# A change to a kernel

A Trainium2 kernel in raw Bass. Each change is traced through the code before it is run; then its result is given, and at the end why.

## The inputs

From the reference program:

~~~python
kernel_name = 'mk_perceiver_d1_seqx_r2_ca53b5'
~~~

The reference program's inputs, by name, type and shape:

~~~text
x: float32 [8, 64, 512]
ctx_1024: float32 [8, 1601, 512]
mask_BxS2_ik0: int32 [8, 1601]
L0_xattn_q_w: float32 [512, 512]
L0_xattn_q_b: float32 [512]
L0_xattn_k_w: float32 [512, 512]
L0_xattn_k_b: float32 [512]
L0_xattn_v_w: float32 [512, 512]
L0_xattn_v_b: float32 [512]
L0_attn_W_q: float32 [512, 512]
L0_ffn_gate_w: float32 [512, 8]
L0_ffn_gate_b: float32 [8]
L0_ffn_w1: float32 [8, 512, 2048]
L0_ffn_b1: float32 [8, 2048]
L0_ffn_w2: float32 [8, 2048, 512]
L0_ffn_b2: float32 [8, 512]
~~~

## The kernel

This version passes the check below. Parts that the changes do not touch are left out, as marked.

~~~python
from contextlib import ExitStack
import concourse.bass as bass
from concourse import mybir
ALU = mybir.AluOpType
ACT = mybir.ActivationFunctionType
AX = mybir.AxisListType
F32 = mybir.dt.float32
F32R = mybir.dt.float32r
BF16 = mybir.dt.bfloat16
I32 = mybir.dt.int32
U32 = mybir.dt.uint32
P = 128
BANK = 512
B, S, D = 8, 64, 512
# ... lines 15 to 17 left out
C = D // P
LK = 1601
HD = 32
HPC = P // HD
KT = -(-LK // P)
KP = KT * P
KC = 400
NKC = 4
LKP = LK + LK % 2
CC = KP // NKC
E, F = 8, 2048
LASTE = E - 1
NP = F // 512
FC = 4
# ... lines 32 to 37 left out
HI, LO_TAIL, LO_MAIN = slice(0, SLOTS), slice(P + HALF, P + HALF + TAIL), slice(2 * P, 3 * P)
SCALE = float(HD) ** -0.5
EPS = 1e-5
BK = 96
B_HI, B_LO, B_HI2 = slice(0, E), slice(32, 32 + E), slice(64, 64 + E)
LOWEST = -3.0e38
def steps_of(last):
    steps = []
    for h in range(2):
        v = [("v", h, j) for j in range((KT + 1) // 2)]
        k = [] if h and last else [("k", 1 - h, j) for j in range(2 * NKC)]
        s = [[("s", 4 * h + 2 * i + rt, j) for j in (2 * u, 2 * u + 1) for rt in range(2)]
             for i in range(2) for u in range(2)]
        e = [("e", 4 * h + r, 0) for r in range(4)]
        t, w = [("t", 2 * h, 0)], [("w", 2 * h, 0), ("w", 2 * h + 1, 0)]
# ... lines 53 to 70 stand in the diff
EARLY_B = 2 * EARLY
MINE = slice(0, EARLY * P)
STEPS = [steps_of(False), steps_of(True)]
ITEMS = [[s for s in steps if s[0] in "vskanq"] for steps in STEPS]
KV = [[s for s in items if s[0] in "kv"] for items in ITEMS]
NW = len(ITEMS[0])
NKV = len(KV[0])
FIRST_K = 2 * NKC
FIRST_C, REST_C = slice(0, C // 2), slice(C // 2, C)
NPT = 2 * (KT + 1)
PTD = 3
TPH = KT // 2 + 1
# ... lines 83 to 85 left out
COPIED = [n for n in FILLED if n[:4] == "turn" or n[0] == "q" or n == "b1"]
COPIED.insert(COPIED.index("turn1_3"), "turn1_3a")
def filled(name):
# ... lines 89 to 101 stand in the diff
    return slice(KC * k, KC * (k + 1) if k < NKC - 1 else LKP)
def wide(bank, k):
    return bank[:, 0:keys(k).stop - KC * k]
def spare(step):
    return step[0] == "v"
RING = [[s for s in items if not spare(s)] for items in ITEMS]
def value_parts(vv, j, n):
# ... lines 109 to 122 stand in the diff
def layer(nc, x, ctxT, mask, qwT, kwT, vwT, wqT, bias3, v_b, gate_w, gate_b, w1, b1, w2, b2, out):
    with ExitStack() as top:
        def sem(name):
            return top.enter_context(nc.semaphore(name))
        def sb(stack, name, shape, dt):
            return stack.enter_context(nc.sbuf_tensor(name, shape, dt))
        x_rows = nc.dram_tensor("x_rows", (E * CAP, D), F32).ap()
# ... lines 130 to 138 stand in the diff
        biasT = sb(top, "biasT", [P, 3 * C], F32)
        stat = sb(top, "stat", [P, 64], F32)
        rsum = sb(top, "rsum", [P, B, 8], F32)
        rtok = sb(top, "rtok", [P, TT, 16], F32)
        xs = sb(top, "xs", [P, TT, D], F32)
        hn = sb(top, "hn", [P, TT, D], F32)
        with ExitStack() as m:
            kw = [sb(m, f"kw_{n}", [P, C, D], F32R) for n in ("hi", "lo")]
            vw = [sb(m, f"vw_{n}", [P, C, D], F32R) for n in ("hi", "lo")]
            cx = [sb(m, f"cx_{n}", [P, C, KP], F32R) for n in ("hi", "lo")]
            kk = [sb(m, f"kk_{n}", [P, 2, LKP], F32R) for n in ("hi", "lo")]
            pr = sb(m, "pr", [P, 4, KP], F32)
# ... lines 151 to 158 stand in the diff
                vv = sb(m2, "vv", [P, KT, 2, 2, 2, 2 * HD], F32R)
                pt = sb(m2, "pt", [P, PTD, 2, 2, 2, P], F32R)
            qw_hi = sb(m, "qw_hi", [P, C, D], F32R)
# ... lines 162 to 190 left out
            before = sb(m, "before", [P, P], BF16)
# ... lines 192 to 224 left out
            xg = sb(m, "xg", [P, C, 2, SLOTS], F32R)
            pick = sb(m, "pick", [P, TT, SLOTS], F32R)
            put = sb(m, "put", [P, ST, T], F32R)
# ... lines 228 to 233 stand in the diff
        ld_kw = [sem(f"k_weight_half_loaded{h}") for h in range(2)]
        ld_kw0, ld_c0 = sem("k_weight_first_rows_loaded"), sem("context_first_rows_loaded")
        kw0_hi, kw0_lo = sem("k_weight_first_rows_hi"), sem("k_weight_first_rows_lo")
# ... lines 237 to 252 left out
        w_full = sem("work_bank_full")
        kv_hi = sem("keys_values_hi")
        w_free = sem("work_bank_drained")
# ... lines 256 to 262 stand in the diff
        mask_done = sem("mask_ready")
        att_over = sem("attention_over")
        ld2 = [sem(f"late_load{i}") for i in range(6)]
# ... lines 266 to 289 left out
        y_main, y_low, y_sum = sem("output_rows_copied"), sem("output_low_lane_copied"), sem("output_tail_summed")
        y_stored, got = sem("output_rows_stored"), sem("output_rows_fetched")
        y_out = sem("expert_output_added")
# ... lines 293 to 300 stand in the diff
        block = top.enter_context(nc.Block())
        def own(eng, sem, value):
            eng.wait_ge(sem, value)
            if not isinstance(value, int):
                eng.nop(nofuse=True)
# ... lines 306 to 311 left out
        @block.sync
        def _(sp):
            def load_chunk(b, k, first=False):
                if not first:
                    own(sp, c_lo, NKC * b + k - 1)
# ... lines 317 to 319 left out
            def load_mask(b):
                src = mask[b:b + 1, :] if isinstance(b, int) else mask[bass.ds(b, 1), :]
                sp.dma_start(pr[:, 0, 0:LK].bitcast(I32), src.broadcast_to([P, LK])).then_inc(ld_mask, 16)
            sp.dma_start(brow[:], bias3).then_inc(ld_b, 16)
            def load_kw(h):
                cols = slice(h * D // 2, (h + 1) * D // 2)
                sp.wait_ge(kw0_lo, 1)
                sp.wait_ge(w_lo, 1)
                sp.dma_start(kwraw[:], kwT[:, cols].rearrange("(c p) n -> p c n", p=P)).then_inc(ld_kw[h], 16)
            for cs, kw_sem, c_sem in ((FIRST_C, ld_kw0, ld_c0), (REST_C, ld_kw[0], ld_raw[0])):
                rows = slice(cs.start * P, cs.stop * P)
# ... lines 331 to 356 left out
            sp.wait_ge(c_lo, NKC * B)
            sp.dma_start(wq2, wqT.rearrange("(c p) n -> p c n", p=P)).then_inc(ld2[1], 16)
            sp.wait_ge(w_free, count(LASTB, 1, ("v", 1, TPH - 1)))
# ... lines 360 to 415 left out
        def _(pool):
            pool.memset(ident[:], 0.0).then_inc(consts, 1)
# ... lines 418 to 423 left out
            pool.memset(pr[:, :, LKP:KP], 0.0).then_inc(consts, 1)
            pool.wait_ge(consts, 6)
            def ctx_lo(b, k):
                own(pool, c_hi, NKC * b + k + 1)
                sl = slice(k * CC, (k + 1) * CC)
                pool.tensor_tensor(cx[1][:, :, sl], raw[:, k % 2], cx[0][:, :, sl].bitcast(F32),
                                   ALU.subtract).then_inc(c_lo, 1)
            pool.wait_ge(c_lo, NKC)
            for b in range(1, B):
                for k in range(NKC):
                    ctx_lo(b, k)
                if b == B // 2:
                    pool.wait_ge(ld2[0], 16)
                    pool.wait_ge(ld_x, 16)
                    for t in range(TT):
                        pool.tensor_tensor(xs[:, t], xs[:, t], vb, ALU.add).then_inc(vb_done, 1)
            pool.wait_ge(c_lo, NKC * B)
# ... lines 441 to 450 left out
            pool.tensor_scalar(slot_id[HALF:P, :, 1], slot_id[HALF:P, :, 1], -float(HALF), None,
                               ALU.add).then_inc(zeroed, 1)
# ... lines 453 to 460 left out
            for t in range(EARLY):
                pool.wait_ge(x_hi, t + 1)
                pool.tensor_tensor(xn[1][:, t], hn[:, t], xn[0][:, t].bitcast(F32), ALU.subtract).then_inc(x_lo, 1)
# ... lines 464 to 482 left out
        def _(act):
            def copy(dst, src, signal):
                act.activation(dst, src, ACT.Copy).then_inc(signal, 1)
# ... lines 486 to 496 left out
            def kv_item(b, last, step):
                kind, h, j = step
                bank = bank_of(last, step)
                act.wait_ge(w_full, count(b, last, step))
# ... lines 501 to 516 left out
            first = slice(0, D // 2)
# ... lines 518 to 538 left out
            copy(qw_hi[:], qwraw[:], q_hi)
            for c in range(C):
                act.wait_ge(t_full, c + 2)
                copy(xnT[0][:, c], yb[c][:], t_out)
            first_keys(range(6, FIRST_K))
            act.wait_ge(ld_vw, 32)
            copy(vw[0][:].rearrange("p (a b) n -> p a b n", a=2), vwraw, w_hi)
            for c in range(C):
                act.wait_ge(t_full, C + 2 + c)
                act.activation(qT[:, c], yb[c][:], ACT.Identity, bias=biasT[:, c:c + 1]).then_inc(q_done, 1)
                if c == 1:
                    act.wait_ge(ld_kw[1], 16)
                    copy(kw[0][:, :, D // 2:D], kwraw[:], w_hi)
            def exponentials(b, r):
                act.wait_ge(nmx_done, 8 * b + r + 1)
                row = pr[:, r % 4, 0:LKP]
                total = rsum[:, b, r:r + 1] if isinstance(b, int) else rsum[:, bass.ds(b, 1), r]
                act.activation(row, row, ACT.Exp, bias=nmx[:, r:r + 1], accum_out=total).then_inc(exp_done, 1)
            def pt_item(b, j):
# ... lines 558 to 572 stand in the diff
                    kind, a, j = step
                    if kind in "kv":
                        kv_item(b, last, step)
                    if kind == "v" and a == 1 and j in LAST_READ and not last:
                        ctx_hi(b + 1, LAST_READ[j])
                    if kind == "e":
                        exponentials(b, a)
# ... lines 580 to 586 stand in the diff
                body(b)
            body(LASTB, True)
            act.wait_ge(pt_hi, NPT * B)
            act.sem_inc(att_over, 1)
            act.activation(stat[:, 60:61], ones[:, 0:1], ACT.Sqrt)
            def w1_part(ph, e, p, fresh=False):
# ... lines 593 to 596 left out
                copy(w1s[0][:, s], w1raw[:, s], w1_hi)
            def w2_part(ph, e, p, fresh=False):
# ... lines 599 to 602 left out
                copy(w2s[0][:, s], w2raw[:, s], w2_hi)
            def turned(k, t, bank):
                act.wait_ge(m_full, filled(f"turn{k}_{t}"))
                copy(hT[:, :, t * P:(t + 1) * P], bank[:].rearrange("p (c n) -> p c n", c=C), m_out)
            def early_query(m_):
                act.wait_ge(m_full, filled(f"q0_{m_}"))
                copy(gT[:, m_, MINE], work[m_ - 1][:, MINE], m_out)
# ... lines 610 to 664 left out
            def expert(ph, e, fresh=False, first=False, last=False):
                n = e + E * ph
                def low_part(p, f):
# ... lines 668 to 673 left out
                    act.activation(hf[:, f], work[f][:, SLOTS:2 * SLOTS], ACT.Identity, bias=bias).then_inc(h_part, 1)
# ... lines 675 to 714 left out
        def _(pe):
            PASSES = ((0, 0), (0, 1), (1, 0))
# ... lines 717 to 722 left out
            def plain(dst, lhs, rhs, n=C):
# ... lines 724 to 728 left out
            pe.transpose(pv[:, 0:3 * C], brow[:], ident[0:3 * C, 0:3 * C]).then_inc(t_full, 1)
# ... lines 730 to 735 left out
            def value_item(h, j, bank):
                for n in range(min(2, KT - 2 * j)):
                    kt = 2 * j + n
# ... lines 739 to 742 left out
            def score_pair(b, last, a, k):
# ... lines 744 to 746 left out
                pe.wait_ge(w_free, before_bank(b, last, both[1]))
                for i, j in PASSES:
                    for rt in range(2):
                        rows = slice(2 * HD * rt, 2 * HD * (rt + 1))
                        ins = pe.matmul(wide(work[bank_of(last, both[rt])], k), qbd[i][rows, cc, :],
                                        kk[j][rows, cc, keys(k)], start=(i, j) == (0, 0), stop=(i, j) == (1, 0))
                        if (i, j) == (1, 0):
                            ins.then_inc(w_full, 1)
            def turn_rows_of(t, bank):
                for c in range(C):
                    last = pe.transpose(bank[:, c * P:(c + 1) * P], qT[:, c, t * P:(t + 1) * P], ident[:])
                return last
            def turn_tile(t, bank):
                for c in range(C):
                    last = pe.transpose(bank[:, c * P:(c + 1) * P], hn[:, t, c * P:(c + 1) * P], ident[:])
                return last
            def early_query(m_, bank):
                return plain(bank[:, MINE], lambda c: wq2[:, c, m_ * P:(m_ + 1) * P], lambda c: hT[:, c, MINE])
            def item(b, last, step):
                kind, a, k = step
                bank = (ptp if spare(step) else work)[bank_of(last, step)]
                if kind == "s":
                    if a % 2 == 0:
                        score_pair(b, last, a, k)
                    return
                if not spare(step):
# ... lines 773 to 778 stand in the diff
                    value_item(a, k, bank)
                elif kind == "a":
                    pe.wait_ge(att_rows, 4 * EARLY_B)
                    turn_rows_of(k, bank).then_inc(w_full, 1)
                elif kind == "n":
                    pe.wait_ge(ln2, k + 1)
                    turn_tile(k, bank).then_inc(w_full, 1)
                elif kind == "q":
                    pe.wait_ge(ld2[1], 16)
                    for t in range(EARLY):
                        pe.wait_ge(w_free, count(b, last, ("n", 0, t)))
                        tokens = slice(t * P, (t + 1) * P)
                        ins = plain(bank[:, tokens], lambda c: wq2[:, c, k * P:(k + 1) * P], lambda c: hT[:, c, tokens])
                    ins.then_inc(w_full, 1)
            READY = {(0, 0): ((kw0_hi, w_hi), (c0_hi, c_hi)), (0, 1): ((c0_lo, c_lo),), (1, 0): ((kw0_lo, w_lo),)}
            for i, j in PASSES:
                for half, cs in enumerate((FIRST_C, REST_C)):
                    for ready in READY[i, j]:
                        pe.wait_ge(ready[half], 1)
                    for m in range(2):
                        for c in range(cs.start, cs.stop):
                            first, final = c == 0 and (i, j) == PASSES[0], c == C - 1 and (i, j) == PASSES[-1]
                            last = pe.matmul(work[m][:, 0:KC], kw[i][:, c, m * P:(m + 1) * P], cx[j][:, c, 0:KC],
                                             start=first, stop=final)
                            if final:
                                last.then_inc(w_full, 1)
            for j in range(2, 4):
                key_item(0, 0, j, work[j])
            for j in range(4, 6):
                pe.wait_ge(w_free, j - 3)
                key_item(0, 0, j, work[j % 4])
            pe.wait_ge(ln1, TT)
            pe.wait_ge(t_out, 1)
            for c in range(C):
                for t in range(TT):
                    last = pe.transpose(yb[c][:, t * P:(t + 1) * P], hn[:, t, c * P:(c + 1) * P], ident[:])
                last.then_inc(t_full, 1)
            for j in range(6, FIRST_K):
                pe.wait_ge(w_free, j - 3)
                key_item(0, 0, j, work[j % 4])
# ... lines 819 to 827 left out
            for m_ in range(1, C):
                products(yb[m_][:], lambda i, c: qw[i][:, c, m_ * P:(m_ + 1) * P],
                         lambda i, c: xnT[i][:, c]).then_inc(t_full, 1)
# ... lines 831 to 869 stand in the diff
                        weighted(b, last, step[1])
                    elif step[0] == "t":
                        for j in turns(step):
                            turn(b, last, j)
                    elif step[0] in "vskanq":
# ... lines 875 to 879 left out
            def self_scores(t, bank):
                plain(bank[:, 0:P], lambda c: hT[:, c, t * P:(t + 1) * P],
# ... lines 882 to 887 left out
            def logits(t):
                pe.wait_ge(m_out, copied(f"turn1_{t}"))
                bank = work[0] if t < EARLY else yb[1]
                return plain(bank[:, t * P:(t + 1) * P], lambda c: hT[:, c, t * P:(t + 1) * P], gate_columns)
            pe.wait_ge(w_free, count(LASTB, 1, ITEMS[1][-1]))
            early_query(1, work[0]).then_inc(m_full, 1)
            pe.wait_ge(pt_lo, NPT * B + PTD)
# ... lines 895 to 901 stand in the diff
            pe.wait_ge(ln2, TT)
            turn_tile(EARLY, yb[1]).then_inc(m_full, 1)
            pe.wait_ge(m_out, copied("q0_3"))
            for t in range(EARLY):
                self_scores(t, work[t])
# ... lines 907 to 910 left out
            for bank, ms in ((work[3], range(0, 2)), (work[0], range(2, C))):
                for m_ in ms:
                    last = plain(bank[:, m_ * P:(m_ + 1) * P], lambda c: wq2[:, c, m_ * P:(m_ + 1) * P],
# ... lines 914 to 1001 left out
            def last_scatter():
                def rows(t, st):
# ... lines 1004 to 1013 left out
                rows(0, 1).then_inc(y_put, 1)
                rows(1, 1).then_inc(y_put, 1)
                rows(TT - 1, 0)
                for t in range(2, TT):
                    rows(t, 1).then_inc(y_put, 1)
# ... lines 1019 to 1046 left out
            def second(ph, e, p):
# ... lines 1048 to 1057 left out
                for f in range(FC):
# ... lines 1059 to 1062 left out
                    begin, end = p == 0 and f == 0, p == NP - 1 and f == FC - 1
# ... lines 1064 to 1132 left out
        def _(dve):
            steps = [0]
            def step(ins):
                ins.then_inc(chain, 1)
                steps[0] += 1
            def join():
                dve.wait_ge(chain, steps[0])
# ... lines 1140 to 1145 left out
            def norm_weights(o, ts, meanwhile=()):
# ... lines 1147 to 1150 left out
                dve.tensor_scalar(v, mv[:, ts[0]:ts[-1] + 1, 1], EPS, None, ALU.add).then_inc(var_done, 1)
# ... lines 1152 to 1163 left out
            def normed(src, dst, signal, t):
                dve.tensor_scalar(dst[:, t], src[:, t], mv[:, t, 0:1], stat[:, 32 + t:33 + t],
                                  ALU.subtract, ALU.mult).then_inc(signal, 1)
# ... lines 1167 to 1174 left out
            def key_lo(h, j, bank):
# ... lines 1176 to 1178 left out
                dve.scalar_tensor_tensor(out=kk[1][:, m, sl], in0=wide(work[bank], k),
                                         scalar=biasT[:, col:col + 1], in1=kk[0][:, m, sl].bitcast(F32),
                                         op0=ALU.add, op1=ALU.subtract).then_inc(w_free, 1)
            def weight_lo(i, w, whole):
                dve.wait_ge(w_hi, i)
                dve.tensor_tensor(w[1], whole, w[0].bitcast(F32), ALU.subtract).then_inc(w_lo, 1)
            step(dve.memset(negmask[:, LK:LKP], LOWEST))
            first = slice(0, D // 2)
            for cs, kw_ready, kw_done, c_ready, c_done in ((FIRST_C, kw0_hi, kw0_lo, c0_hi, c0_lo),
                                                           (REST_C, w_hi, w_lo, c_hi, c_lo)):
                dve.wait_ge(kw_ready, 1)
                dve.tensor_tensor(kw[1][:, cs, first], kwraw[:, cs], kw[0][:, cs, first].bitcast(F32),
                                  ALU.subtract).then_inc(kw_done, 1)
                dve.wait_ge(c_ready, 1)
                dve.tensor_tensor(cx[1][:, cs, 0:CC], raw[:, 0, cs], cx[0][:, cs, 0:CC].bitcast(F32),
                                  ALU.subtract).then_inc(c_done, 1)
            def first_ctx_lo(k):
                dve.wait_ge(c_hi, k + 1)
                sl = slice(k * CC, (k + 1) * CC)
                dve.tensor_tensor(cx[1][:, :, sl], raw[:, k % 2], cx[0][:, :, sl].bitcast(F32),
                                  ALU.subtract).then_inc(c_lo, 1)
# ... lines 1200 to 1208 left out
            def query_blocks(b, h):
                def parts(a):
                    rows = slice(HD * a, HD * (a + 1))
                    cols = slice((a % 2) * S, (a % 2 + 1) * S)
# ... lines 1213 to 1218 left out
                for a in range(HPC):
                    src, (hi, lo) = parts(a)
                    dve.tensor_tensor(lo, src, hi.bitcast(F32), ALU.subtract).then_inc(qbd_done, 1)
# ... lines 1222 to 1239 left out
            def item(b, last, step):
                kind, a, k = step
                bank = (ptp if spare(step) else work)[bank_of(last, step)]
                if kind in "kv":
                    dve.wait_ge(kv_hi, NKV * b + FIRST_K + KV[last].index(step) + 1)
                if kind == "k":
                    key_lo(a, k, bank_of(last, step))
                elif kind == "v":
                    n = min(2, KT - 2 * k)
                    hi, lo = value_parts(vv, k, n)
                    src = by_pair(bank, n)
                    dve.tensor_tensor(lo[0], src[0], hi[0].bitcast(F32), ALU.subtract)
                    dve.tensor_tensor(lo[1], src[1], hi[1].bitcast(F32), ALU.subtract).then_inc(w_free, 1)
                elif kind == "a":
                    dve.wait_ge(w_full, count(b, last, step))
                    scaled(k, bank).then_inc(w_free, 1)
                elif kind == "n":
                    dve.wait_ge(w_full, count(b, last, step))
                    dve.tensor_copy(hT[:, :, k * P:(k + 1) * P], bank[:].rearrange("p (c n) -> p c n", c=C)
                                    ).then_inc(w_free, 1)
                elif kind == "q":
                    dve.wait_ge(w_full, count(b, last, step))
                    dve.tensor_copy(gT[:, k, MINE], bank[:, MINE]).then_inc(w_free, 1)
                elif kind == "s":
                    own(dve, w_full, count(b, last, step))
                    sl = keys(k)
                    dve.tensor_tensor_reduce(pr[:, a % 4, sl], wide(bank, k), negmask[:, sl], SCALE, LOWEST,
                                             ALU.add, ALU.max, smx[:, a, k:k + 1]).then_inc(w_free, 1)
                    if k == NKC - 1:
                        dve.wait_ge(w_free, count(b, last, step))
                        dve.tensor_reduce(nmx[:, a:a + 1], smx[:, a], AX.X, ALU.max,
                                          negate=True).then_inc(raw_nmx, 1)
                        own(dve, raw_nmx, 8 * b + a + 1)
# ... lines 1273 to 1291 stand in the diff
                    tok = slice(b * S, (b + 1) * S) if isinstance(b, int) else bass.ds(b * S, S)
                    ins = dve.tensor_tensor(qT[rows, g, tok], summed[rows, cols], summed[rows, low], ALU.add)
                ins.then_inc(att_rows, 1)
            def body(b, last=False):
                for step in STEPS[last]:
# ... lines 1297 to 1307 stand in the diff
                        dve.wait_ge(w_free, count(b, last, ("a", 0, j)))
                        dve.wait_ge(vb_done, TT)
                        residual(j)
                    if kind == "l":
                        norm_weights(2, range(EARLY))
                    if kind == "m":
                        normed(xs, hn, ln2, j)
                    if kind == "q":
                        row_weights(range(EARLY, TT))
                    if kind in "vskanq":
# ... lines 1318 to 1330 left out
            dve.tensor_tensor(qw_lo[:], qwraw[:], qw_hi[:].bitcast(F32), ALU.subtract).then_inc(q_lo, 1)
            for c in range(C):
                dve.wait_ge(t_out, c + 2)
                dve.tensor_tensor(xnT[1][:, c], yb[c][:], xnT[0][:, c].bitcast(F32), ALU.subtract).then_inc(xt_lo, 1)
# ... lines 1335 to 1343 left out
            dve.sem_inc(pt_lo, PTD)
            dve.sem_inc(pv_free, 1)
# ... lines 1346 to 1356 left out
            def w1_part(n, p):
                s = p % 2
                dve.wait_ge(w1_hi, NP * n + p + 1)
                dve.tensor_tensor(w1s[1][:, s], w1raw[:, s], w1s[0][:, s].bitcast(F32),
                                  ALU.subtract).then_inc(w1_lo, 1)
            def w2_part(n, p):
                s = p % 2
                dve.wait_ge(w2_hi, NP * n + p + 1)
                dve.tensor_tensor(w2s[1][:, s], w2raw[:, s], w2s[0][:, s].bitcast(F32),
                                  ALU.subtract).then_inc(w2_lo, 1)
            def add(t, bank):
                dve.wait_ge(m_full, filled(f"own{t}"))
# ... lines 1369 to 1390 left out
            def choose(ts, bank, name):
# ... lines 1392 to 1408 left out
                dve.tensor_tensor(chosen[:, r], best[:, 0, r], best[:, 1, r], ALU.add).then_inc(chosen_done, 1)
            def picks(ts, bank, name, done):
# ... lines 1411 to 1413 left out
                dve.scalar_tensor_tensor(out=place[:, r, 0:E],
                                         in0=bank[:, ts[0] * E:(ts[-1] + 1) * E].rearrange("p (t e) -> p t e", e=E),
                                         scalar=1.0, in1=chosen[:, r], op0=ALU.add, op1=ALU.mult).then_inc(place_done, 1)
# ... lines 1417 to 1422 left out
            dve.tensor_tensor(xn[1][:, EARLY], hn[:, EARLY], xn[0][:, EARLY].bitcast(F32), ALU.subtract).then_inc(last_x_lo, 1)
            picks(range(EARLY), work[1], "earlier0", 1)
            choose(range(EARLY, TT), yb[1], "logits1")
            dve.tensor_tensor(wts[:, 0], top8[:, :, 1], top8[:, :, 0], ALU.subtract).then_inc(gate_diff, 1)
            picks(range(EARLY, TT), work[2], "earlier1", 2)
            dve.tensor_copy(ones_e[:], ones[0:E, :]).then_inc(placeT_done, 1)
            def gathered(n):
                for i in range(2):
                    dve.wait_ge(xg_hi, 2 * n + i + 1)
                    dve.tensor_tensor(xg[:, 2 * i:2 * i + 2, 1], yb[2 + i][:, 0:2 * SLOTS].rearrange("p (c n) -> p c n", c=2),
                                      xg[:, 2 * i:2 * i + 2, 0].bitcast(F32), ALU.subtract).then_inc(xg_lo, 1)
            def row(e):
                mine = ident[0:E, e:e + 1] if isinstance(e, int) else ident[0:E, bass.ds(e, 1)]
                dve.tensor_scalar(place_e[:], placeT[:], mine, None, ALU.mult).then_inc(row_done, 1)
# ... lines 1437 to 1441 left out
            def output_rows(e):
                dve.wait_ge(y_low, e + 1)
                dve.tensor_tensor(y_out_rows[0:TAIL, 1], yb[1][0:TAIL, :], y_low_rows[0:TAIL], ALU.add).then_inc(y_sum, 1)
# ... lines 1445 to 1452 left out
            def outputs(o):
                for i in range(ST):
                    dve.wait_ge(y_hi, ST * o + i + 1)
                    dve.tensor_tensor(ys[1][:, i], yb[i][:], ys[0][:, i].bitcast(F32), ALU.subtract).then_inc(y_lo, 1)
            def add_outputs(o, e):
                dve.wait_ge(y_out, TT * (o + 1))
                for t in range(TT):
# ... lines 1460 to 1462 left out
                    dve.scalar_tensor_tensor(out=xs[:, t], in0=src[:], scalar=col, in1=xs[:, t],
                                             op0=ALU.mult, op1=ALU.add).then_inc(y_out, 1)
            def biases(ts):
                for t in ts:
                    dve.wait_ge(m_full, filled(f"b2_{t}"))
                    dve.tensor_tensor(xs[:, t], xs[:, t], yb[2 + t % 2][:], ALU.add).then_inc(y_out, 1)
            def choice_weights():
# ... lines 1470 to 1490 left out
                dve.tensor_tensor(cw_k[:, :, B_LO], cw[:], cw_hi[:].bitcast(F32), ALU.subtract).then_inc(cw_done, 1)
# ... lines 1492 to 1496 left out
            def slot_numbers():
                dve.wait_ge(b2_hi, 1)
                dve.tensor_tensor(b2s[B_HI2], b2raw[B_HI2], b2s[B_HI2].bitcast(F32), ALU.subtract).then_inc(b2_lo, 1)
# ... lines 1500 to 1518 left out
            def expert(ph, e, fresh=False, first=False, last=False):
                n = e + E * ph
                def summed_up(p, f):
                    dve.wait_ge(h_part, FC * (NP * n + p) + f + 1)
                    dve.tensor_tensor(hf[:, f], work[f][:, 0:SLOTS], hf[:, f], ALU.add).then_inc(h_sum, 1)
                def hidden_lo(p, f):
                    dve.wait_ge(h_hi, FC * (NP * n + p) + f + 1)
                    for lo, part in ((LO_MAIN, slice(0, P)), (LO_TAIL, slice(P, SLOTS))):
                        ins = dve.scalar_tensor_tensor(out=hs[:, p % 2, f, lo], in0=hf[:, f, part], scalar=0.0,
                                                       in1=hs[:, p % 2, f, part].bitcast(F32), op0=ALU.max,
                                                       op1=ALU.subtract)
                    ins.then_inc(h_lo, 1)
# ... lines 1531 to 1627 left out
~~~

## The check

Each version is built for the chip and then run in the instruction-level simulator with its race detector on. The run must end, and the outputs must be finite and agree with the reference within bounds. A version can fail by a data race, a semaphore race, a deadlock, NaN or inf, wrong values, a read of memory that it has not written, or a refusal by the build. The simulator fills memory that was never written with NaN and refuses most reads of bytes that still belong to an earlier tile.

## Change 1, to the kernel above

~~~diff
--- before.py
+++ after.py
@@ -53,18 +53,18 @@
         if h and last:
             norms = [("m", 0, j) for j in range(EARLY)]
             steps += s[0] + v[0:1] + norms[0:1] + v[1:2] + s[1] + e[0:1] + v[2:3] + norms[1:2] + e[1:2] + v[3:4]
-            steps += norms[2:] + s[2] + v[4:6] + s[3]
+            steps += norms[2:] + s[2] + v[4:6] + s[3] + t
             turned, queried = [("n", 0, j) for j in range(EARLY)], [("q", 0, m) for m in range(EARLY_Q)]
-            steps += v[6:] + e[2:] + turned + t + queried + w
+            steps += v[6:] + e[2:] + turned + w[:1] + queried + w[1:]
             continue
         steps += s[0] + v[0:2] + s[1] + e[0:1] + v[2:3] + e[1:2] + v[3:4] + s[2] + v[4:6] + s[3]
-        steps += e[2:3] + v[6:] + e[3:]
+        steps += t + e[2:3] + v[6:] + e[3:]
         if last:
             a, r = [("a", 0, j) for j in range(EARLY)], [("r", 0, j) for j in range(EARLY)]
-            steps += k[:1] + a[:1] + k[1:2] + r[:1] + a[1:2] + k[2:3] + r[1:2] + a[2:] + k[3:4] + r[2:] + k[4:5] + [("l", 0, 0)]
+            steps += k[:1] + a[:1] + k[1:2] + r[:1] + a[1:2] + k[2:3] + r[1:2] + a[2:] + k[3:4] + r[2:] + k[4:5] + [("l", 0, 0)] + k[5:6]
         else:
-            steps += k[:5]
-        steps += t + k[5:6] + w[:1] + k[6:] + w[1:]
+            steps += k[:6]
+        steps += w[:1] + k[6:] + w[1:]
     return steps
 EARLY = TT - 1
 EARLY_Q = 1
@@ -89,13 +89,15 @@
     return FILLED.index(name) + 1
 def copied(name):
     return COPIED.index(name) + 1
+TURNED_BY = [2, TPH + 2, 2 * TPH]
+FIRST_TURNS = [(2, 3), (TPH + 2, TPH + 3)]
+NEXT_TURN = {0: 4, 2: 5, 3: 6, 4: 7, 5: 8, 8: 11, 9: 12, 10: 13}
+PAIR_OF = [3, 3, 2, 0, 1, 2, 0, 1, 2, 1, 2, 0, 1, 2]
 def turns(step):
     if step[0] not in "tw":
         return range(0)
-    g, base = step[1], 2 * TPH * (step[1] // 2)
-    if step[0] == "t":
-        return range(base, base + 2)
-    return range(base + 2, base + TPH + 2) if g % 2 == 0 else range(base + TPH + 2, base + 2 * TPH)
+    base, stage = 2 * TPH * (step[1] // 2), 0 if step[0] == "t" else 1 + step[1] % 2
+    return range(base + (TURNED_BY[stage - 1] if stage else 0), base + TURNED_BY[stage])
 def count(b, last, step):
     return NW * b + FIRST_K + ITEMS[last].index(step) + 1
 def keys(k):
@@ -109,14 +111,33 @@
     return [[vv[:, 2 * j:2 * j + n, :, rt, rt if hi else 1 - rt, :] for rt in range(2)] for hi in (True, False)]
 def by_pair(bank, n):
     return [bank[:, 0:n * 2 * P].rearrange("p (n g r d) -> p n g r d", n=n, g=2, r=2)[:, :, :, rt, :] for rt in range(2)]
+def ring_banks(last):
+    banks, scored, others, late = [], 0, 0, False
+    for kind, a, j in STEPS[last]:
+        if kind == "s":
+            banks.append(scored % 4)
+            scored, others, late = scored + 1, 0, False
+        elif kind == "w":
+            others, late = 0, True
+        elif kind in "kanq":
+            plain = others % 4 if others < 4 or last else 2 + others % 2
+            banks.append(2 if last and (kind, j) == ("k", 5) else plain)
+            others += 1
+    return banks
+BANKS = [ring_banks(False), ring_banks(True)]
 def bank_of(last, step):
-    return step[2] % PTD if spare(step) else RING[last].index(step) % 4
+    return step[2] % PTD if spare(step) else BANKS[last][RING[last].index(step)]
 def before_bank(b, last, step):
     q = RING[last].index(step)
-    if q >= 4:
-        return count(b, last, RING[last][q - 4])
-    other = max(m for m in range(len(RING[0])) if m % 4 == q)
-    return NW * b + FIRST_K + max(ITEMS[0].index(RING[0][other]) + 1 - NW, q - 3)
+    bank = BANKS[last][q]
+    mine = [m for m in range(q) if BANKS[last][m] == bank]
+    if mine:
+        return count(b, last, RING[last][mine[-1]])
+    other = max(m for m in range(len(RING[0])) if BANKS[0][m] == bank)
+    return NW * b + FIRST_K + max(ITEMS[0].index(RING[0][other]) + 1 - NW, bank - 3)
+def before_pair(b, last, pair, weighed):
+    earlier = STEPS[last][:STEPS[last].index(weighed)]
+    return count(b, last, [m for m in earlier if m in RING[last] and bank_of(last, m) // 2 == pair][-1])
 def pt_before(j):
     last = j - PTD if j >= PTD else max(m for m in range(NPT) if m % PTD == j) - NPT
     return last + 1 + PTD
@@ -130,9 +151,11 @@
         y_rows = nc.dram_tensor("y_rows", (LASTE * SLOTS, D), F32).ap()
         x_by_expert = x_rows.rearrange("(e s) d -> e s d", e=E)
         y_by_expert = y_rows.rearrange("(e s) d -> e s d", e=LASTE)
-        work = [top.enter_context(nc.psum_tensor(f"work{i}", [P, BANK], F32)) for i in range(4)]
-        ptp = [top.enter_context(nc.psum_tensor(f"ptp{i}", [P, BANK], F32)) for i in range(3)]
-        pv = top.enter_context(nc.psum_tensor("pv", [P, BANK], F32))
+        pairs = [top.enter_context(nc.psum_tensor(n, [P, 2, BANK], F32)) for n in ("work01", "work23", "ptp01", "ptp2_pv")]
+        work = [pairs[i // 2][:, i % 2] for i in range(4)]
+        ptp = [pairs[2][:, 0], pairs[2][:, 1], pairs[3][:, 0]]
+        pv = pairs[3][:, 1]
+        sums = [ptp[2], pv]
         ident = sb(top, "ident", [P, P], F32)
         ones = sb(top, "ones", [P, P], F32)
         qT = sb(top, "qT", [P, C, T], F32)
@@ -151,8 +174,7 @@
             negmask = sb(m, "negmask", [P, LKP], BF16)
             raw = sb(m, "raw", [P, 2, C, CC], F32)
             qbd = [sb(m, f"qbd_{n}", [P, 2, P], F32R) for n in ("hi", "lo")]
-            folded = sb(m, "folded", [P, 2 * P], F32)
-            summed = sb(m, "summed", [P, 2 * P], F32)
+            folded = sb(m, "folded", [P, 2, 2 * P], F32)
             smx = sb(m, "smx", [P, 8, NKC], F32)
             nmx = sb(m, "nmx", [P, 8], F32)
             with ExitStack() as m2:
@@ -228,6 +250,7 @@
         wq2 = raw[:].rearrange("p a c n -> p (a c n)")[:, 0:C * D].rearrange("p (c n) -> p c n", c=C)
         vb = hn[:, TT - 1]
         qw = [qw_hi, qw_lo]
+        summed = folded[:, 0]
         vwraw = pr[:, 1:3, 0:D * C // 2].rearrange("p a (b n) -> p a b n", n=D)
         ld_x, ld_b = sem("x_loaded"), sem("biases_loaded")
         ld_qw, ld_vw = sem("q_weight_loaded"), sem("v_weight_loaded")
@@ -256,7 +279,8 @@
         raw_nmx = sem("raw_row_maximum")
         nmx_done = sem("row_maximum_ready")
         exp_done = sem("row_exponentials_ready")
-        folded_done, att_rows = sem("low_rows_moved"), sem("attention_rows_ready")
+        folded_done, att_rows = sem("first_sums_moved"), sem("attention_rows_ready")
+        sums_done = sem("group_sums_ready")
         pt_full, pt_hi, pt_lo = sem("probabilities_transposed"), sem("probabilities_hi"), sem("probabilities_lo")
         pt_used = sem("probabilities_used")
         pv_free = sem("weighted_values_drained")
@@ -293,8 +317,15 @@
         stored = sem("output_stored")
         yb = ptp + [pv]
         turn_banks = [work[1], work[2], yb[2], work[3]]
-        def sum_bank(last, g):
-            return work[3] if last and g == 3 else pv
+        def sum_parts():
+            halves = [slice(2 * HD * rt, 2 * HD * (rt + 1)) for rt in range(2)]
+            return [(halves[rt], halves[1 - rt], slice(rt * 2 * P, (rt + 1) * 2 * P)) for rt in range(2)]
+        def turned_block(j, units):
+            jj = j % (2 * TPH)
+            start = 2 * P if jj == 1 else 0
+            return pairs[PAIR_OF[jj]][:, :, start:start + units * S].rearrange("p a (u q) -> p a u q", q=S)
+        def pt_part(j, n, part):
+            return pt[:, j % PTD, 0:n, :, part, :].rearrange("p n r (a q) -> p a (n r) q", a=2)
         def scattered(ph, e):
             return 0 if ph == 0 else 1 + E * (ph - 1) + e
         last_banks = [yb[2], yb[3], work[0], work[1]]
@@ -558,15 +589,14 @@
                 act.wait_ge(pt_full, NPT * b + j + 1)
                 act.wait_ge(pt_used, NPT * b + pt_before(j))
                 n = min(2, KT - 2 * (j % TPH))
-                copy(pt[:, j % PTD, 0:n, :, 0, :],
-                     ptp[j % PTD][:, 0:n * 2 * P].rearrange("p (n r d) -> p n r d", n=n, r=2), pt_hi)
-            def fold(b, last, g):
+                copy(pt_part(j, n, 0), turned_block(j, 2 * n), pt_hi)
+            def fold(b, g):
                 act.wait_ge(pt_used, NPT * b + TPH * (g + 1) + PTD)
-                if last and g == 3:
-                    act.wait_ge(pv_free, 4 * b + g + 1)
-                sums = sum_bank(last, g)
-                act.activation(folded[0:2 * HD, :], sums[2 * HD:P, 0:2 * P], ACT.Copy)
-                act.activation(folded[2 * HD:P, :], sums[0:2 * HD, 2 * P:4 * P], ACT.Copy).then_inc(folded_done, 1)
+                act.wait_ge(att_rows, 4 * b + g)
+                for rows, others, cols in sum_parts():
+                    act.activation(folded[rows, 0], sums[0][rows, cols], ACT.Copy)
+                    ins = act.activation(folded[rows, 1], sums[0][others, cols], ACT.Copy)
+                ins.then_inc(folded_done, 1)
             LAST_READ = {(CC * (k + 1) - 1) // (2 * P): k for k in range(NKC)}
             def body(b, last=False):
                 for step in STEPS[last]:
@@ -580,7 +610,7 @@
                     for j in turns(step):
                         pt_item(b, j)
                     if kind == "w":
-                        fold(b, last, a)
+                        fold(b, a)
                     if kind == "l":
                         root(2, range(EARLY))
             for b in range(LASTB):
@@ -773,6 +803,8 @@
                     pe.wait_ge(w_free, before_bank(b, last, step))
                 elif k >= PTD:
                     pe.wait_ge(w_free, count(b, last, ("v", a, k - PTD)))
+                elif k == PTD - 1:
+                    pe.wait_ge(pv_free, 4 * b + 2 * a + 1)
                 if kind == "k":
                     key_item(b + 1 if a == 0 else b, a, k, bank)
                 elif kind == "v":
@@ -831,39 +863,56 @@
             pe.wait_ge(w_lo, 3)
             pe.sem_inc(pt_used, PTD)
             def turn(b, last, j):
-                g, first = j // TPH, 2 * (j % TPH)
-                pe.wait_ge(pt_lo, NPT * b + pt_before(j))
-                if j % (2 * TPH) == 0:
-                    pe.wait_ge(w_free, count(b, last, ("v", g // 2, TPH - 1)))
+                g, jj, first = j // TPH, j % (2 * TPH), 2 * (j % TPH)
+                h, pair = g // 2, PAIR_OF[jj]
+                if jj == 0:
+                    pe.wait_ge(w_free, count(b, last, ("v", h, 5)))
+                    pe.wait_ge(pv_free, 4 * b + 2 * h + 1)
+                if jj == 2:
+                    pe.wait_ge(w_free, count(b, last, ("v", h, TPH - 1)))
+                if jj in (3, 4):
+                    pe.wait_ge(w_free, before_pair(b, last, pair, ("w", 2 * h, 0)))
+                elif jj == 11:
+                    pe.wait_ge(w_free, before_pair(b, last, pair, ("w", 2 * h + 1, 0)))
+                elif jj > 4:
+                    owner = max(i for i in range(jj) if PAIR_OF[i] == pair)
+                    pe.wait_ge(pt_lo, NPT * b + 2 * TPH * h + owner + 1 + PTD)
                 if j % TPH == 0:
                     pe.wait_ge(exp_done, 8 * b + 2 * g + 2)
-                for n in range(min(2, KT - first)):
-                    for rt in range(2):
-                        ins = pe.transpose(ptp[j % PTD][:, (2 * n + rt) * P:(2 * n + rt + 1) * P],
-                                            pr[:, (2 * g + rt) % 4, (first + n) * P:(first + n + 1) * P], ident[:])
+                units = min(4, 2 * (KT - first))
+                block = turned_block(j, units)
+                for u in range(units):
+                    n, rt = u // 2, u % 2
+                    for a in range(2):
+                        rows = slice(S * a, S * (a + 1))
+                        ins = pe.transpose(block[:, a, u], pr[rows, (2 * g + rt) % 4, (first + n) * P:(first + n + 1) * P],
+                                           ident[rows, rows])
                 ins.then_inc(pt_full, 1)
-            def weigh(b, last, j):
+            def weigh(b, j):
                 g, first = j // TPH, 2 * (j % TPH)
                 pe.wait_ge(pt_lo, NPT * b + j + 1 + PTD)
-                sums = sum_bank(last, g)
-                if first == 0 and sums is pv:
+                if j % (2 * TPH) == 0:
+                    pe.wait_ge(pt_lo, NPT * b + j + 2 + PTD)
+                if first == 0:
                     pe.wait_ge(pv_free, 4 * b + g + 1)
-                elif first == 0:
-                    pe.wait_ge(w_free, count(b, last, ITEMS[last][-1]))
                 for n in range(min(2, KT - first)):
                     kt = first + n
                     for rt in range(2):
-                        ins = pe.matmul(sums[:, rt * 2 * P:(rt + 1) * 2 * P],
-                                         vv[:, kt, g % 2, rt].rearrange("p a d -> p (a d)"),
-                                         pt[:, j % PTD, n, rt].rearrange("p a d -> p (a d)"),
-                                         start=(kt == 0 and rt == 0), stop=(kt == KT - 1 and rt == 1))
+                        for a in range(2):
+                            rows = slice(S * a, S * (a + 1))
+                            ins = pe.matmul(sums[a][:, rt * 2 * P:(rt + 1) * 2 * P],
+                                            vv[rows, kt, g % 2, rt].rearrange("p a d -> p (a d)"),
+                                            pt[rows, j % PTD, n, rt].rearrange("p a d -> p (a d)"),
+                                            start=(kt == 0 and rt == 0), stop=(kt == KT - 1 and rt == 1))
                 ins.then_inc(pt_used, 1)
             def weighted(b, last, g):
-                end = 2 * TPH * (g // 2 + 1)
-                for j in range(TPH * g, TPH * (g + 1)):
-                    if j + 2 < end:
-                        turn(b, last, j + 2)
-                    weigh(b, last, j)
+                base = 2 * TPH * (g // 2)
+                for jj in FIRST_TURNS[g % 2]:
+                    turn(b, last, base + jj)
+                for jj in range(TPH * (g % 2), TPH * (g % 2 + 1)):
+                    weigh(b, base + jj)
+                    if jj in NEXT_TURN:
+                        turn(b, last, base + NEXT_TURN[jj])
             def body(b, last=False):
                 for step in STEPS[last]:
                     if step[0] == "w":
@@ -895,7 +944,7 @@
             pe.wait_ge(att_rows, 4 * B)
             turn_rows_of(EARLY, yb[0]).then_inc(m_full, 1)
             pe.wait_ge(ld2[4], 16)
-            pe.wait_ge(pv_free, 4 * B)
+            pe.wait_ge(pv_free, 4 * B + 1)
             pe.transpose(pv[:, 0:P], b1r[:], ident[:]).then_inc(m_full, 1)
             for m_ in range(2, C):
                 early_query(m_, work[m_ - 1]).then_inc(m_full, 1)
@@ -1273,19 +1322,19 @@
                         dve.tensor_scalar(nmx[:, a:a + 1], nmx[:, a:a + 1], 1024.0, 1 / 1024.0,
                                           ALU.mult, ALU.mult).then_inc(nmx_done, 1)
             def pt_item(b, j):
-                dve.wait_ge(pt_hi, NPT * b + j + 1)
+                dve.wait_ge(pt_hi, NPT * b + j + (2 if j % (2 * TPH) == 0 else 1))
                 n = min(2, KT - 2 * (j % TPH))
-                dve.tensor_tensor(pt[:, j % PTD, 0:n, :, 1, :],
-                                  ptp[j % PTD][:, 0:n * 2 * P].rearrange("p (n r d) -> p n r d", n=n, r=2),
-                                  pt[:, j % PTD, 0:n, :, 0, :].bitcast(F32), ALU.subtract).then_inc(pt_lo, 1)
-            def group_out(b, last, g):
-                own(dve, folded_done, 4 * b + g + 1)
-                sums = sum_bank(last, g)
-                for rt in range(2):
-                    rows = slice(2 * HD * rt, 2 * HD * (rt + 1))
-                    ins = dve.tensor_tensor(summed[rows], sums[rows, rt * 2 * P:(rt + 1) * 2 * P], folded[rows], ALU.add)
+                dve.tensor_tensor(pt_part(j, n, 1), turned_block(j, 2 * n), pt_part(j, n, 0).bitcast(F32),
+                                  ALU.subtract).then_inc(pt_lo, 1)
+            def group_out(b, g):
+                dve.wait_ge(folded_done, 4 * b + g + 1)
+                for rows, others, cols in sum_parts():
+                    dve.tensor_tensor(folded[rows, 0], sums[1][rows, cols], folded[rows, 0], ALU.add)
+                    ins = dve.tensor_tensor(folded[rows, 1], sums[1][others, cols], folded[rows, 1], ALU.add)
                 ins.then_inc(pv_free, 1)
                 dve.wait_ge(pv_free, 4 * b + g + 2)
+                dve.tensor_tensor(summed, folded[:, 0], folded[:, 1], ALU.add).then_inc(sums_done, 1)
+                dve.wait_ge(sums_done, 4 * b + g + 1)
                 for a in range(HPC):
                     rows, cols = slice(HD * a, HD * (a + 1)), slice(S * (a % 2), S * (a % 2 + 1))
                     low = slice(P + S * (a % 2), P + S * (a % 2 + 1))
@@ -1297,11 +1346,8 @@
                     kind, a, j = step
                     for i in turns(step):
                         pt_item(b, i)
-                    if kind == "w" and not (last and a == 2):
-                        if last and a == 3:
-                            group_out(b, last, 2)
-                            dve.wait_ge(att_rows, 4 * b + 3)
-                        group_out(b, last, a)
+                    if kind == "w":
+                        group_out(b, a)
                     if last and step == ("v", 0, 1):
                         row_weights(range(EARLY))
                     if kind == "r":
~~~

### Trace

1. The diff, in its order:
 - `steps_of`: moves `t` to right after `s[3]`, and splits `w` around `queried`.
 - `TURNED_BY`, `FIRST_TURNS`, `NEXT_TURN`, `PAIR_OF`, `turns`: new transpose schedule.
 - `ring_banks`, `before_bank`, `before_pair`: new bank choice for the work ring.
 - PSUM: four two-bank tensors; `work`, `ptp`, `pv` become views; `sums = [ptp[2], pv]`.
 - SBUF: `folded` becomes [P,2,256] and `summed` its half 0.
 - Semaphore `sums_done` is added; `sum_bank` goes; `turned_block` and `pt_part` arrive.
 - ACT: `pt_item` reads both banks of a pair; `fold` copies four blocks of `sums[0]`.
 - PE: value item k = 2 waits on `pv_free`; `turn`, `weigh`, `weighted` are rewritten; the late b1 wait becomes `4 * B + 1`.
 - DVE: `pt_item` waits one `pt_hi` further for the first item of a half; `group_out` reads `sums[1]`.

2. Constants. KT = 13, KP = 1664, TPH = 7, NPT = 28, PTD = 3. `TURNED_BY` = [2, 9, 14], so "t" covers jj 0 and 1, the even "w" covers 2 to 8, the odd "w" 9 to 13. PE order is 0, 1 | 2, 3, weigh 0, 4, weigh 1, weigh 2, 5, weigh 3, 6, weigh 4, 7, weigh 5, 8, weigh 6 | 9, 10, weigh 7, weigh 8, 11, weigh 9, 12, weigh 10, 13, weigh 11 to 13. Each jj is turned once, in `pt_full` order, and before its weigh. ACT and DVE walk the same ranges.

3. Space. PSUM is 4 x 2 banks = 8 banks, as before. `folded` takes 2048 bytes per partition, the same as the old `folded` plus `summed`. Space closes.

4. Ring banks, ordinary half. k0 to k5 take banks 0, 1, 2, 3, 2, 3. After w the count resets, so k6 and k7 take 0 and 1. Does k6 overwrite turn 6, which used pair 0? `weigh` of 6 waits `pt_lo` for 6 before PE reaches k6, and turns 7 and 8 sit in pairs 1 and 2. Turn 3 (pair 0) and turn 4 (pair 1) wait on `before_pair`, whose last entries are k1 and k5. Turn 11 (pair 0) waits for k7. The rest wait `pt_lo` of their owner: jj 5 on 2, jj 6 on 3, jj 7 on 4, jj 8 on 5, jj 9 on 7, jj 10 on 8, jj 12 on 9, jj 13 on 10. In the last batch, k5 is forced to bank 2, and the before-bank lookup follows actual banks. These reuses close.

5. Value items and ptp. v2 uses ptp2, which held sums: `pe.wait_ge(pv_free, 4 * b + 2 * a + 1)` gives 4b+1 for h = 0 and 4b+3 for h = 1, with the initial `dve.sem_inc(pv_free, 1)`; both mean that every earlier group has been drained. v6 uses ptp0 and comes after "t", while jj 0 and 1 use only ptp2 and pv. Turn 2 (ptp0, ptp1) waits for v6. It closes.

6. Deadlock at the earlier "t". Turn 0 needs `exp_done` 8b+2g+2: at h = 0 rows 0 and 1, at h = 1 rows 4 and 5. Both e items precede `t` in `STEPS`. It also needs v5, which lies before `s[3]`. DVE at jj 0 waits `pt_hi` 28b+2, which ACT reaches after item 1 with nothing from DVE; `pt_used` for items 0 and 1 comes from the previous half or the initial increment of 3. No cycle is seen here.

7. Row tiles. `turn` transposes 64 rows with `ident[rows, rows]` to a [128, 64] output; a = 0 goes to the pair's first bank, a = 1 to the second. `weigh` likewise uses `sums[a]` for rows 64a. The Trainium skill's page on PSUM forbids different row tiles in one bank at one time; here they are in different banks. The start flag at kt = 0, rt = 0 clears each bank's bits once, and the rt = 1 columns then overwrite. Values hold.

8. Fold and sums. Head rows sit in the four quadrants. ACT writes `folded[rows,0]` from `sums[0][rows]` and `folded[rows,1]` from `sums[0][others]`; DVE adds the `sums[1]` counterparts, waits `pv_free`, adds halves, waits `sums_done`. ACT's next fold waits `att_rows` 4b+g, so `folded` is not overwritten while it is read. ACT reads ptp2 and DVE reads pv only after `folded_done`. It closes.

9. The first pair of turns. `PAIR_OF[0] = PAIR_OF[1] = 3`; `start = 2 * P if jj == 1 else 0`. jj 0 fills columns 0:256 of both ptp2 and pv, jj 1 fills columns 256:512 of the same two banks. Is turn 1 ordered against the readers of turn 0? In `turn`, the branches are jj == 0, jj == 2, jj in (3, 4), jj == 11 and jj > 4; jj = 1 meets none, and `j % TPH` is 1. So PE issues the eight transposes of turn 1 directly behind turn 0.

10. ACT's side: `act.wait_ge(pt_full, NPT * b + j + 1)` is unchanged. At b = 0, j = 0 it needs 1, which turn 0's last transpose gives. `pt_used` needs `pt_before(0)` = 27 - 28 + 1 + 3 = 3, given at start. ACT then copies columns 0:256 of both banks while PE may be writing columns 256:512 of both. Nothing orders them: the bytes differ, the banks and all four quadrants are the same.

11. Could ACT be late enough by other waits? Before "t", ACT's last work is v5, and turn 0 itself waits for v5's `w_free`, which needs ACT's half of v5. ACT is therefore normally idle at `pt_full`, and turn 1 is running when it fires. The Trainium skill's page on PSUM states that TensorE writing and ScalarE reading one bank and quadrant collide even at disjoint columns, without arbitration.

12. DVE's side: the new `j + (2 if j % (2 * TPH) == 0 else 1)` holds its jj 0 read until ACT has read both blocks, and `weigh` 0 waits for two `pt_lo`. These close ACT against DVE and PE against DVE in pair 3. The PE against ACT edge for turn 1 has no matching wait. It recurs in each half of each batch.

13. Weighing. Ring reuse, v banks, fold and deadlock all close. The one open place is turn 1 writing ptp2 and pv during ACT's copy of turn 0's block, reached at the first "t" of the first batch. Since the bytes do not overlap, only a check by bank reports it, and the check counts a PSUM bank conflict as a data race. Forecast: the run stops on that conflict; should disjoint columns go unreported, the version would likely pass.

Verdict before the run: it fails with a data race (chance of passing: 34 in 100).

### Result

The version failed with a data race.

~~~text
PsumBankConflict: PSUM bank conflict (core 0): Activation READ(ptp2_pv) and the earlier PE WRITE(ptp2_pv) both use PSUM bank 6, partitions 0-31, and nothing orders them: the earlier instruction is PE instruction #368 and engine Activation is only synchronized with PE instructions through #361.
Prior Instruction I-4597 :  PE Matmult out=[dt.float32@ptp2_pv_set+448:[[1024, 128], [1, 64]]] in=[dt.float32@ident_set:[[128, 64], [1, 64]], dt.float32@pr_set+2048:[[6656, 64], [1, 128]]] start_tensor_calc=True stop_tensor_calc=True is_transpose=True tile_size=(64, 128) tile_position=(0, 0) 
Current Instruction I-864 : ACT Activation wait:S[probabilities_used]>=3 out=[dt.float32r@pt_set:[[3072, 128], [64, 2], [256, 4], [1, 64]]] in=[dt.float32@ptp2_pv_set:[[1024, 128], [512, 2], [1, 256]], 0, 1, 0] func=ActivationFunctionType.Copy  update:S[probabilities_hi]++1
~~~

## Trying a fix

Steps 9 to 11 found it. PE #368 writes ptp2_pv+448 from pr+2048: turn 1, u = 3, a = 0, seventh transpose after #361, turn 0's last. The Activation copy of turn 0 knows only #361. ACT must wait for both turns; PE waiting on ACT would add a handshake.

~~~diff
--- before.py
+++ after.py
@@ -587,5 +587,5 @@
                 act.activation(row, row, ACT.Exp, bias=nmx[:, r:r + 1], accum_out=total).then_inc(exp_done, 1)
             def pt_item(b, j):
-                act.wait_ge(pt_full, NPT * b + j + 1)
+                act.wait_ge(pt_full, NPT * b + j + (2 if j % (2 * TPH) == 0 else 1))
                 act.wait_ge(pt_used, NPT * b + pt_before(j))
                 n = min(2, KT - 2 * (j % TPH))
~~~

For jj 0 ACT now waits for the count that turn 1 raises, so all sixteen transposes precede its first read of pair 3. PE reaches turn 1 without needing that copy, so no cycle arises. DVE already waits for both ACT copies, and weigh 0 for both `pt_lo`. No other pair holds two live blocks. The remaining risk is a second fault hidden behind this early stop, in the new bank reuse or in left-out late code. Chance of passing: 80 in 100.

The patched version passed the check.

The pass confirms that ACT's wait for both turns orders its reads of pair 3, and the check found no second fault behind the first stop; the patched version was not run on a chip. The patch cures the fault. It gives up the overlap of ACT's first copy with turn 1, in each half of each batch. The other items keep their wait.

## Why change 1 failed

The rule that decides the case comes from the message and from the Trainium skill's page on PSUM: accesses by two engines have to be ordered per bank and 32-partition quadrant, even for disjoint columns. Before the change successive items took different banks, `ptp[j % PTD]`, and `pt_lo` held turn j until the earlier item in its bank had been read.

On a chip such an overlap raises `PSUM_COLLISION`, and the reader mostly gets wrong data (not run for this kernel).

The trace in hindsight. The forecast was right. Steps 9 and 10 decided it, and they hold. The message settles step 13's doubt about disjoint columns: they are reported. The patched version's pass leaves the checker no complaint about the bank reuse, the fold or a deadlock in steps 4 to 8. Step 11's statement that ACT is normally idle is a timing estimate, which the finding does not need. The trace named no second fault, and none appeared.

To carry over. When a change packs the outputs of two successive TensorE steps into one PSUM bank, check that each ScalarE or VectorE read of that bank is ordered against both steps wherever they share a 32-partition quadrant, even at disjoint columns: either the read waits for the later step too, or the later step waits for the read.
